# A change to a kernel

A Trainium2 kernel in raw Bass. Each change is traced through the code before it is run; then its result is given, and at the end why.

## The inputs

The reference program's inputs, by name, type and shape:

~~~text
x: float32 [2, 1024, 256]
ctx_1024: float32 [2, 64, 256]
mask_Bx1xSxS2_bk1: bool [2, 1, 1024, 64]
L0_attn_WQ: float32 [16, 16, 256]
L0_attn_WK: float32 [16, 16, 256]
L0_attn_WV: float32 [16, 16, 256]
L0_attn_WO: float32 [16, 256, 16]
L0_xattn_Wq: float32 [256, 256]
L0_xattn_bq: float32 [256]
L0_xattn_Wk: float32 [256, 256]
L0_xattn_bk: float32 [256]
L0_xattn_Wv: float32 [256, 256]
L0_xattn_bv: float32 [256]
L0_xattn_Wo: float32 [256, 256]
L0_xattn_bo: float32 [256]
L0_ffn_input_ids: int32 [2, 128]
L0_ffn_gate_w: float32 [16, 256]
L0_ffn_gate_b: float32 [16]
L0_ffn_w13: float32 [16, 256, 256]
L0_ffn_w2: float32 [16, 256, 128]
L0_ffn_w13_s: float32 [256, 256]
L0_ffn_w2_s: float32 [256, 128]
~~~

## The kernel

This version passes the check below. Parts that the changes do not touch are left out, as marked.

~~~python
from contextlib import ExitStack
import concourse.bass as bass
from concourse import mybir
F32 = mybir.dt.float32
F32R = mybir.dt.float32r
BF16 = mybir.dt.bfloat16
U8 = mybir.dt.uint8
I32 = mybir.dt.int32
U32 = mybir.dt.uint32
ALU = mybir.AluOpType
ACT = mybir.ActivationFunctionType
AX = mybir.AxisListType
P = 128
B, S, D, H, DH = 2, 1024, 256, 16, 16
KC = D // P
T = B * S
NT = T // P
TB = S // P
S2 = 64
E, TOPK, INTER = 16, 4, 128
XR = D + E + TOPK + 1
REGION = T + P
# ... lines 23 to 28 stand in the diff
SCALE = DH ** -0.5
NEG = -1e30
MASKED = -4e15
HG = 4
NG = B * H // HG
GB = H // HG
VW = DH + 1
HS = 32
SPLIT_Q = (0, 1, 2, 0, 1, 0)
SPLIT_K = (0, 0, 0, 1, 1, 2)
KR = len(SPLIT_Q) * DH
# ... lines 40 to 52 stand in the diff
        _w = min(CH, P * (_i + 1) - CH * _c)
        if _w > 0:
            _n = min(HG, CH // _w)
            A_JOBS += [(_i, _c, _w, _h, _n) for _h in range(0, HG, _n)]
NA = len(A_JOBS)
B_JOBS = [(c, j, pr) for c in range(NC) for j in range((c + 1) * CH // P) for pr in range(2)]
# ... lines 59 to 93 left out
def vector_order(g):
# ... lines 95 to 97 left out
    m = out.index(("M", 0))
    early = [s for s in out[:m] if s[0] == "A2"]
# ... lines 100 to 107 stand in the diff
    for step in range(2 * NT + LAGS["I"]):
        for kind, lag in LAGS.items():
# ... lines 110 to 123 left out
        for kind, after, c in SHARED_STEPS:
# ... lines 125 to 130 left out
        for kind, b in (("U", s + 2), ("T", s + 4), ("H", s + 1), ("D", s)):
# ... lines 132 to 134 left out
def build(nc, a, out, qk_parts, l_dram, slots, sums_of, marks):
    with ExitStack() as ctx:
        def sb(name, shape, dt):
            return ctx.enter_context(nc.sbuf_tensor(name, shape, dt))
        def sem(name):
            return ctx.enter_context(nc.semaphore(name))
        def wait(eng, s, value):
            if not isinstance(value, int) or value > 0:
                eng.wait_ge(s, value)
# ... lines 144 to 149 left out
        xT = sb("x_T", [P, KC, T], F32)
# ... lines 151 to 157 left out
        ks = stacks[:, 14336:20480].bitcast(BF16).rearrange("p (u h s) -> p u h s", u=3, h=HG)
        vg_flat = vg[:].rearrange("p u t h v -> p (u t h v)")
# ... lines 160 to 166 stand in the diff
        temps = sb("temps", [P, 6144], F32)
# ... lines 168 to 173 left out
        on_mem = sb("o_norm", [P, NG * S], F32)
# ... lines 175 to 182 left out
        sg = ct[:, 0:1024].rearrange("p (u s) -> p u s", u=2)
# ... lines 184 to 196 stand in the diff
        w_mem = sb("w_o1_xqkv", [P, 2048], F32)
        wo1 = w_mem[:, 0:512].rearrange("p (c n) -> p c n", c=GB // 2)
        wxq, wxk, wxv = (w_mem[:, 512 * i:512 * i + 512].rearrange("p (c n) -> p c n", c=KC) for i in (1, 2, 3))
        used = [0]
# ... lines 201 to 206 stand in the diff
        bk = sb("b_k", [P, 2], F32)
        gw = sb("gate_w", [P, KC, E], F32)
# ... lines 209 to 211 left out
        identf = sb("ident_f", [P, P], F32)
# ... lines 213 to 229 left out
        biased_mem = over_w(NT * (E + TOPK))
# ... lines 231 to 235 left out
        comb = over_w(NT * E).rearrange("p (t e) -> p t e", t=NT)
        mpick = over_w(NT * E // 2).bitcast(BF16).rearrange("p (t e) -> p t e", t=NT)
        msum = over_w(NGR * E // 2).bitcast(BF16).rearrange("p (q e) -> p q e", q=NGR)
        mtile = over_w(E)
        vrow = over_w(GMAX * E).rearrange("p (t e) -> p t e", t=GMAX)
        rtop = over_w(NT * 8).rearrange("p (t e) -> p t e", t=NT)
        ridx = over_w(NT * TOPK).bitcast(I32).rearrange("p (t k) -> p t k", t=NT)
# ... lines 243 to 251 stand in the diff
        assert used[0] <= 2048
        brow = onehot[:, E:E + 1]
        ctmp = rtop.rearrange("p t e -> p (t e)")[:, 0:XB4 * E].rearrange("p (u e) -> p u e", u=XB4)
        later = rtop.rearrange("p t e -> p (t e)")[:, XB4 * E:XB4 * (E + TOPK)].rearrange("p (u k) -> p u k", u=XB4)
        place = rtop.rearrange("p t e -> p (t e)")[:, XB4 * (E + TOPK):XB4 * (E + TOPK + 1)]
        above = biased_mem[:, 0:E * E].rearrange("p (e i) -> p e i", e=E)
        tabrow = picked_mem[0:2, 0:P].bitcast(I32)
        ones = nmx[:].rearrange("p c h i -> p (c h i)").bitcast(BF16)
        slot_base = nm[:].rearrange("p u n -> p (u n)")[:, 0:2 * E].bitcast(BF16)
        earlier = causA
        assert stacks_at == vg_at + 4 * 3072 and temps_at == stacks_at + 4 * 20480
# ... lines 263 to 266 left out
        s13s = nc.alloc_sbuf_tensor_at("s13_split", [P, 2, KC * 2 * INTER], F32R, offset=temps_at + 4 * 4096)
# ... lines 268 to 271 left out
        xs_h = nc.alloc_sbuf_tensor_at("x_high", [P, KC, T], F32R, offset=on_at)
        xs_l = nc.alloc_sbuf_tensor_at("x_low", [P, KC, T], F32R, offset=xT_at)
# ... lines 274 to 278 left out
        ps = ctx.enter_context(nc.psum_tensor("ps", [P, 8, CH], F32))
# ... lines 280 to 294 left out
        l_spread = [sem(f"l_spread{u}") for u in range(2)]
        b_ready, b_exp, pv_done, o_kept, l_moved, l_recip, o_done, vg_ready = (
            sem(n) for n in ("b_ready", "b_exp", "pv_done", "o_kept", "l_moved", "l_recip", "o_done", "vg_ready"))
        y_ready, ln_in, ln_chain, ln_pow, ln_done, xT_ready, xT_kept = (
            sem(n) for n in ("y_ready", "ln_in", "ln_chain", "ln_pow", "ln_done", "xT_ready", "xT_kept"))
        kv_ready, kv_kept, mask_ready, xq_ready, xq_kept = (
            sem(n) for n in ("kv_ready", "kv_kept", "mask_ready", "xq_ready", "xq_kept"))
        xs_ready, xs_max, xs_sub, xp_exp, xpT_ready, xpT_kept, xo_recip, xo_norm, xoT_ready = (
# ... lines 303 to 309 stand in the diff
        scattered = [sem(f"scattered{q}") for q in range(NGR)]
        tab_out, tab_in, rows_in, padded = (sem(n) for n in ("tab_out", "tab_in", "rows_in", "padded"))
        ln_shift = sem("ln_shift")
        w_hi, w_lo, xs_hi, xs_lo, h_hi, h_lo = (sem(n) for n in ("w_hi", "w_lo", "xs_hi", "xs_lo", "h_hi", "h_lo"))
        g_ready, g_silu, h_done, moe_y, y_added = (
            sem(n) for n in ("g_ready", "g_silu", "h_done", "moe_y", "y_added"))
        xb_in = [sem(f"block_in{u}") for u in range(XB)]
        xb_T, xb_hi, xb_lo, gu_ready, gu_silu, hb_done, hb_T, hb_hi, hb_lo, yb_ready, c_ready = (
# ... lines 318 to 324 stand in the diff
        V_BANKS = (6, 7, 6, 7, 6, 2, 3, 4)
        QK = [(b, o, t) for b in range(B) for o in range(2) for t in range(2)]
# ... lines 327 to 339 left out
        P1_DVE += [_tail[2]] + _tail[:2] + _tail[3:]
# ... lines 341 to 347 stand in the diff
            return (1, b // 4 + 1) if b % 4 == 3 else (0, b + 1 - (b + 1) // 4)
        KV_TILES = (5, 15)
# ... lines 350 to 358 left out
        def _(sp):
# ... lines 360 to 434 left out
            for i in range(4):
                some = slice(4 * i, 4 * i + 4)
                sp.dma_start(w13r[:, some, 1], a["w13"][:, some]).then_inc(ld_we[i], 16)
                sp.dma_start(w2r[:, some, 1], a["w2"][:, some]).then_inc(ld_we[i], 16)
            sp.dma_start(consts, a["consts"]).then_inc(ld_const, 16)
# ... lines 440 to 443 left out
            sp.wait_ge(o_scaled, NG)
# ... lines 445 to 469 stand in the diff
                if b % XB4 == 0:
                    upto = min(b + XB4, NBK)
                    _, four = nc.values_load_multi_w_load_instructions(
                        tabrow[1:2, b:upto], engines=[mybir.EngineType.SP], min_val=0, max_val=ROWS - P,
# ... lines 474 to 481 stand in the diff
                                 sums_of[0:TOPK * T].rearrange("(k p j) d -> p k j d", k=TOPK, p=P)
# ... lines 483 to 488 left out
        def _(pool):
# ... lines 490 to 549 left out
            def w_low(e):
                pool.wait_ge(w_hi, 2 * e + 2)
                for raw, high, low in zip(raw_of(e), part_of(e, 0), part_of(e, 1)):
# ... lines 553 to 559 stand in the diff
                power(t)
# ... lines 561 to 565 left out
            for kind, n in XO:
# ... lines 567 to 577 left out
                if kind == "C":
                    q, t, k = n
                    if (t, k) == (FIRST[q], 0):
                        pool.wait_ge(r_index, q + 1)
                        pool.wait_ge(r_comb, q + 1)
                        pool.wait_ge(ln_done, NT + FIRST[q + 1])
                    pool.indirect_dma_start(
                        slots, bass.IndirectOffsetOnAxis(ridx[:, t, k:k + 1].bitcast(U32), 0),
                        xe[:, t, :], None).then_inc(scattered[q], 16)
            for b in range(NBK):
# ... lines 588 to 594 stand in the diff
                act.wait_ge(qk_ready, n + 1)
# ... lines 596 to 598 left out
                nc.scalar.activation(parts[:, n % 2, 0, :], src, ACT.Copy).then_inc(part_a, 1)
# ... lines 600 to 650 left out
            def shared(c):
                act.wait_ge(g_ready, c + 1)
                wait(act, h_done, c - 1)
                nc.scalar.activation(sg[:, c % 2, :], ps[:, c % 2, :], ACT.Silu).then_inc(g_silu, 1)
                act.wait_ge(h_done, c + 1)
                wait(act, moe_y, c - 1)
                if c == 0:
                    act.wait_ge(xo_ready, 2 * NT)
                if c == 1:
                    act.wait_ge(y_ready, 2 * NT)
                nc.scalar.activation(hs[c % 2][:, 0], hT[:, c % 2, :], ACT.Copy).then_inc(h_hi, 1)
            def x_high(c):
                act.wait_ge(xT_kept, NT + 4 * c + 4)
# ... lines 664 to 669 stand in the diff
                    if n >= 2:
# ... lines 671 to 690 left out
                if kind == "X":
                    act.wait_ge(xT_ready, NT + n + 1)
                    nc.scalar.activation(xT[:, :, P * n:P * n + P],
                                         ps[:, 7, 0:D].rearrange("p (c s) -> p c s", c=KC),
                                         ACT.Copy).then_inc(xT_kept, 1)
                if kind == "L":
                    act.wait_ge(r_logit, n + 1)
                    size = GROUPS[n]
                    nc.scalar.activation(score[:, FIRST[n]:FIRST[n + 1], :],
                                         ps[:, 7, D:D + size * E].rearrange("p (t e) -> p t e", t=size),
                                         ACT.Exp, scale=-1.0).then_inc(r_kept, 1)
                    for c in CHUNKS_OF[n]:
# ... lines 703 to 715 stand in the diff
                    if b >= 3:
                        act.wait_ge(gu_ready, b - 2)
                    else:
                        act.wait_ge(g_ready, 4)
                    nc.scalar.activation(xsp[b % 3][:, 0].rearrange("p k s -> p (k s)"), ps[:, b % 2, 0:D],
                                         ACT.Copy).then_inc(xb_hi, 1)
# ... lines 722 to 728 left out
                if kind == "H":
# ... lines 730 to 732 left out
                    else:
                        act.wait_ge(moe_y, 4)
                    nc.scalar.activation(hsp[:, b % 3, 0], ps[:, 4 + b % 2, 0:P], ACT.Copy).then_inc(hb_hi, 1)
# ... lines 736 to 744 stand in the diff
                wait(act, ln_shift, NT + c)
# ... lines 746 to 751 left out
        def _(dve):
# ... lines 753 to 756 left out
            def group(g, order):
                for kind, n in order:
                    if kind in ("A", "A2"):
# ... lines 760 to 764 left out
                        nc.vector.tensor_reduce(nmx[:, c, h0:h0 + nh, i],
                                                ps[:, A_BANKS[n % 3], 0:w * nh].rearrange("p (h k) -> p h k", h=nh),
                                                axis=AX.X, op=ALU.max, negate=True).then_inc(a_max, 1)
# ... lines 768 to 836 left out
            for t in range(NT + 1):
                if KV_TILES[0] <= t < KV_TILES[1]:
                    span = KV_TILES[1] - KV_TILES[0]
                    at = t - KV_TILES[0]
# ... lines 841 to 859 left out
            def link(instruction, n=1):
                instruction.then_inc(r_chain, 1)
                steps[0] += n
                dve.wait_ge(r_chain, steps[0])
            def norm_shift(n, slot):
# ... lines 865 to 870 stand in the diff
                    dve.wait_ge(filled, 12)
                dve.wait_ge(r_kept, q + 1)
# ... lines 873 to 909 left out
            def slot_rows(q):
# ... lines 911 to 914 left out
                link(nc.vector.tensor_tensor(vrow[:, 0:size], rank, mpick[:, tiles], ALU.mult))
# ... lines 916 to 948 stand in the diff
                dve.wait_ge(r_logit, GROUP_OF[c][-1] + 1)
                nc.vector.tensor_tensor(xs_l[:, :, CH * c:CH * c + CH], xT[:, :, CH * c:CH * c + CH],
                                        xs_h[:, :, CH * c:CH * c + CH], ALU.subtract).then_inc(xs_lo, 1)
            def shared(c):
                dve.wait_ge(g_silu, c + 1)
                wait(dve, h_hi, c - 1)
                wait(dve, h_lo, c - 1)
                nc.vector.tensor_tensor(hT[:, c % 2, :], ps[:, 2 + c % 2, :], sg[:, c % 2, :],
                                        ALU.mult).then_inc(h_done, 1)
                dve.wait_ge(h_hi, c + 1)
                wait(dve, moe_y, c - 1)
                nc.vector.tensor_tensor(hs[c % 2][:, 1], hT[:, c % 2, :], hs[c % 2][:, 0],
                                        ALU.subtract).then_inc(h_lo, 1)
            def add_shared(c):
                dve.wait_ge(moe_y, c + 1)
                for q in GROUP_OF[c]:
                    dve.wait_ge(scattered[q], 16 * TOPK * GROUPS[q])
                for i in range(4):
                    t = 4 * c + i
                    nc.vector.tensor_tensor(x[:, t, :], y_of(c, i), x[:, t, :], ALU.add).then_inc(y_added, 1)
            for kind, n in XO:
# ... lines 970 to 1002 left out
                if kind == "I":
# ... lines 1004 to 1022 stand in the diff
                at, blocks = XB4 * g % XB, slice(XB4 * g, XB4 * g + n)
                link(nc.vector.tensor_tensor(ctmp[:, 0:n], xblk[:, at:at + n, D:D + E], ohb[:, blocks, 0:E], ALU.mult))
                link(nc.vector.reduce_sum(cblk[:, blocks], ctmp[:, 0:n], axis=AX.X))
                link(nc.vector.tensor_tensor(later[:, 0:n], xblk[:, at:at + n, D + E:D + E + TOPK],
                                             own[:, blocks].unsqueeze(2).to_broadcast([P, n, TOPK]), ALU.is_gt))
# ... lines 1028 to 1035 stand in the diff
                    if b >= 3:
                        dve.wait_ge(gu_ready, b - 2)
                    nc.vector.tensor_tensor(xsp[b % 3][:, 1].rearrange("p k s -> p (k s)"), ps[:, b % 2, 0:D],
                                            xsp[b % 3][:, 0].rearrange("p k s -> p (k s)"),
# ... lines 1040 to 1045 stand in the diff
                        dve.wait_ge(hb_T, b - 2)
                    else:
                        dve.wait_ge(h_hi, 4)
                        dve.wait_ge(h_lo, 4)
                    nc.vector.tensor_tensor(hblk[:, b % 3, :], ps[:, 2 + b % 2, INTER:2 * INTER], gsil[:, b % 3, :],
                                            ALU.mult).then_inc(hb_done, 1)
                if kind == "H":
                    dve.wait_ge(hb_hi, b + 1)
                    nc.vector.tensor_tensor(hsp[:, b % 3, 1], ps[:, 4 + b % 2, 0:P], hsp[:, b % 3, 0],
                                            ALU.subtract).then_inc(hb_lo, 1)
# ... lines 1056 to 1064 stand in the diff
                dve.wait_ge(ld_acc[c], 32)
                dve.wait_ge(y_added, 4 * c + 4)
                nc.vector.tensor_tensor(x[:, tiles], x[:, tiles], accb[:, 0, tiles], ALU.add).then_inc(acc_in, 1)
# ... lines 1068 to 1104 left out
        def _(pe):
# ... lines 1106 to 1220 left out
            for t in range(NT + 4):
# ... lines 1222 to 1237 left out
                if s >= 0 and s % 4 == 3:
                    pe.wait_ge(xT_kept, s + 1)
                    for o in range(2):
                        if s >= 4:
                            pe.wait_ge(xq_kept, s // 4 * 2 + o - 1)
                        for k in range(KC):
# ... lines 1244 to 1261 stand in the diff
                    for n, (hp, wp) in enumerate(PASSES):
                        last = nc.tensor.matmul(y_of(c, i), hs[c % 2][:, hp, P * i:P * i + P], s2s[:, wp],
                                                start=(i % 2 == 0 and n == 0), stop=(n == 2),
                                                skip_group_check=True)
                last.then_inc(moe_y, 1)
            oT_turned, ranked = [0], [0]
            def ranks(q):
# ... lines 1269 to 1271 left out
                    pe.wait_ge(ld_const, 48)
# ... lines 1273 to 1278 stand in the diff
                for i in range(size - 1):
# ... lines 1280 to 1282 left out
                if q:
                    nc.tensor.matmul(rank, ones, msum[:, q - 1].unsqueeze(1).to_broadcast([P, size, E]),
# ... lines 1285 to 1291 stand in the diff
            pe.wait_ge(ln_in, NT)
            pe.wait_ge(xT_kept, NT)
            pe.wait_ge(kv_kept, 20)
# ... lines 1295 to 1297 left out
            for kind, n in XO:
# ... lines 1299 to 1314 left out
                if kind == "V":
# ... lines 1316 to 1319 left out
                    for r in range(4):
                        at = 2 * VW * (4 * o + r)
# ... lines 1322 to 1348 left out
                if kind == "L":
                    pe.wait_ge(xT_kept, NT + FIRST[n + 1])
                    pe.wait_ge(xT_kept, NT + tiles)
                    logits = n + 1
                    for t in range(FIRST[n], FIRST[n + 1]):
                        at = D + E * (t - FIRST[n])
                        for k in range(KC):
                            last = nc.tensor.matmul(ps[:, 7, at:at + E], xT[:, k, P * t:P * t + P],
# ... lines 1357 to 1374 stand in the diff
            for kind, b in BLOCKS:
                if kind == "T":
                    pe.wait_ge(xb_in[b % XB], 16 * (b // XB + 1))
# ... lines 1378 to 1388 stand in the diff
                            tabrow[0:1, b:upto], engines=[mybir.EngineType.PE], min_val=0, max_val=E - 1,
                            skip_runtime_bounds_check_because="clamped by VectorE")
                        expert.update(zip(range(b, upto), four))
                if kind == "U":
# ... lines 1393 to 1398 stand in the diff
                            last = nc.tensor.matmul(ps[:, 2 + b % 2, 0:D], xsp[b % 3][:, xp, k, :],
                                                    w13s[:, bass.ds(expert[b], 1), wp, at:at + 2 * INTER],
                                                    start=(k == 0 and n == 0), stop=(k == KC - 1 and n == 2))
                    last.then_inc(gu_ready, 1)
                if kind == "H":
                    pe.wait_ge(hb_done, b + 1)
                    if b >= 2:
# ... lines 1406 to 1411 stand in the diff
                    if b >= 2:
# ... lines 1413 to 1415 left out
                    else:
                        pe.wait_ge(xT_kept, 2 * NT)
                        pe.wait_ge(r_kept, NGR)
# ... lines 1419 to 1436 left out
def kernel(**inputs):
# ... lines 1438 to 1467 left out
    row, col = np.arange(P)[:, None], np.arange(P)[None, :]
# ... lines 1469 to 1473 left out
    base[0], base[1], base[2] = T * np.arange(E), P * np.arange(E), 1
    data["slot_base"] = base.reshape(P, 4 * E).astype(bf)
# ... lines 1476 to 1482 stand in the diff
    nc = bacc.Bacc("TRN2", target_bir_lowering=False, num_devices=1)
# ... lines 1484 to 1491 left out
    slots = nc.dram_tensor("expert_slots", (ROWS, XR), F32, kind="Internal").ap()
    sums_of = nc.dram_tensor("expert_outputs", (TOPK * T + (2 * E - 1) * P, D), F32, kind="Internal").ap()
    marks = nc.dram_tensor("block_marks", (NBK + 1, E + 1), F32, kind="Internal").ap()
# ... lines 1495 to 1498 left out
~~~

## The check

Each version is built for the chip and then run in the instruction-level simulator with its race detector on. The run must end, and the outputs must be finite and agree with the reference within bounds. A version can fail by a data race, a semaphore race, a deadlock, NaN or inf, wrong values, a read of memory that it has not written, or a refusal by the build. The simulator fills memory that was never written with NaN and refuses most reads of bytes that still belong to an earlier tile. The race detector takes semaphore waits and drains, with what follows from them, as order. Queue order serves between TensorE's matmuls and transposes, except in the row-tile case below; on another engine it does not order a compute instruction's write after an earlier compute instruction's read, whatever the distance. It also counts as data races, when nothing orders them, two engines on one PSUM bank and 32-partition quadrant, reads included; two matmuls from different row tiles of one tiling mode into one bank and quadrant; and two Pool instructions in which different Q7 cores both read or both write the same 16 partitions, the cores being counted from each operand's start partition. A wait on an engine's compute instruction covers its earlier compute instructions. Most reads of SBUF or PSUM bytes last written under another tensor's name are refused, padding included.

## Change 1, to the kernel above

~~~diff
--- before.py
+++ after.py
@@ -23,6 +23,7 @@
 ROWS = E * REGION + (E - 1) * P
 NBK = T * TOPK // P + E - 1
 XB, XB4 = 8, 4
+YB = 8
 PASSES = ((0, 0), (0, 1), (1, 0))
 ROUTE_SCALE = 2.5
 EPS = 1e-5
@@ -40,13 +41,16 @@
 KM = KR + 3
 CH = 512
 NC = S // CH
-GROUPS = (4, 4, 4, 2, 1, 1)
+GROUPS = (2, 4, 2, 2, 2, 2, 2)
 NGR = len(GROUPS)
 FIRST = [sum(GROUPS[:q]) for q in range(NGR + 1)]
 GMAX = max(GROUPS)
 CHUNKS_OF = [[c for c in range(T // CH) if FIRST[q] < 4 * c + 4 <= FIRST[q + 1]] for q in range(NGR)]
 GROUP_OF = [[q for q in range(NGR) if FIRST[q] < 4 * c + 4 and FIRST[q + 1] > 4 * c] for c in range(T // CH)]
 PIECES = 3
+EARLY = 5
+NB1 = 32
+assert -(-(FIRST[EARLY] * P * TOPK - E * (P - 1)) // P) >= NB1
 A_JOBS = []
 for _i in range(TB):
     for _c in range(NC):
@@ -100,8 +104,9 @@
     return [s for s in out[:m] if s[0] != "A2"] + [out[m]] + early + out[m + 1:]
 LAGS = {"S": 0, "T": 2, "V": 4, "N": 4, "P": 5, "O": 5, "Y": 6, "Z": 7, "X": 8, "L": 9, "R": 9, "M": 10, "Q": 10,
         "W": 11, "K": 12, "I": 12}
-SHARED_STEPS = (("G", 3, 0), ("G", 5, 1), ("E", 5, 0), ("E", 7, 1), ("D", 7, 0), ("A", 8, 0), ("G", 9, 2), ("D", 9, 1),
-                ("E", 10, 2), ("A", 10, 1), ("D", 11, 2), ("A", 12, 2))
+SHARED_STEPS = (("G", 3, 0), ("G", 4, 1), ("G", 4, 2), ("G", 5, 3), ("E", 5, 0), ("B", 5, 0), ("E", 6, 1), ("D", 6, 0),
+                ("U", 7, 0), ("D", 7, 1), ("A", 7, 0), ("A", 8, 1), ("G", 8, 4), ("G", 9, 5), ("E", 10, 2), ("G", 10, 6),
+                ("G", 10, 7), ("D", 11, 2), ("E", 11, 3), ("A", 11, 2))
 def x_order():
     out, waiting = [], []
     ends = {2 * FIRST[q + 1] - 1: q for q in range(NGR)}
@@ -160,7 +165,8 @@
         kbd = vg_flat[:, 0:2048].rearrange("p (o b h k) -> p o b h k", o=2, b=B, h=8)
         vbd = vg_flat[:, 2048:2048 + B * H * VW].rearrange("p (b r v) -> p b r v", b=B, r=8)
         xblk = vg_flat[:, 0:XB * XR].rearrange("p (u n) -> p u n", u=XB)
-        consts = vg_flat[:, 2730:2730 + 306]
+        consts = vg_flat[:, 2730:2730 + 306 + E]
+        c127 = vg_flat[:, 3036:3036 + E]
         c128, bcol, b128, erow = consts[:, 0:16], consts[:, 16:17], consts[:, 17:18], consts[:, 18:34]
         tri = consts[:, 34:290].rearrange("p (e f) -> p e f", e=E)
         numbers = consts[:, 290:306]
@@ -184,13 +190,13 @@
         hT = ct[:, 1024:2048].rearrange("p (u s) -> p u s", u=2)
         gsil = ct[:, 0:384].rearrange("p (u s) -> p u s", u=3)
         hblk = ct[:, 1024:1408].rearrange("p (u s) -> p u s", u=3)
-        yb = on_mem[:, 1024:2048].rearrange("p (u d) -> p u d", u=4)
-        marked = on_mem[:, 2560:2560 + (NBK + 1) * (E + 1)]
-        ohb = marked.rearrange("p (b e) -> p b e", e=E + 1)
+        yb = xT[:].rearrange("p c t -> p (c t)")[:, 0:YB * D].rearrange("p (u d) -> p u d", u=YB)
         wqkv_mem = sb("w_qkv", [P, KC * 3 * D], F32)
         wqkv = wqkv_mem[:, :].rearrange("p (c n) -> p c n", c=KC)
         bv = wqkv_mem[:, 0:D]
         bo = wqkv_mem[:, D:2 * D]
+        marked = wqkv_mem[:, 0:(NBK + 1) * (E + 1)]
+        ohb = marked.rearrange("p (b e) -> p b e", e=E + 1)
         mask_words = wqkv_mem[:, 2 * D:2 * D + NT * S2 // 4].bitcast(mybir.dt.uint32)
         mask8 = mask_words.bitcast(U8).rearrange("p (t k) -> p t k", t=NT)
         mask = wqkv_mem[:, 3 * D:3 * D + NT * S2 // 2].bitcast(BF16).rearrange("p (t k) -> p t k", t=NT)
@@ -201,6 +207,7 @@
         def over_w(words):
             used[0] += words
             return w_mem[:, used[0] - words:used[0]]
+        kept_y = [sb("shared_y", [P, 4, D], F32)[:], on_mem[:, 2560:3584].rearrange("p (t d) -> p t d", t=4)]
         wxo = sb("w_xo", [P, KC, D], F32)
         ctxT = sb("ctx_T", [P, KC, B, 2, S2], F32)
         bq = sb("b_q", [P, 2], F32)
@@ -243,9 +250,10 @@
         prow = over_w(E).bitcast(I32)
         nblk, endb, gcol, gend = over_w(E), over_w(E), over_w(E + 1), over_w(E)
         bexp, bfirst = over_w(1), over_w(1)
-        bcol_kept = over_w(1)
+        bcol_kept, bused = over_w(1), over_w(1)
         tabF = over_w(2)
         onehot = over_w(E + 1)
+        used_e = over_w(E)
         own = sb("own_row", [P, NBK + 1], F32)[:]
         cblk = over_w(NBK + 1)
         idxs = over_w(NBK + 1).bitcast(I32)
@@ -303,7 +311,7 @@
             sem(n) for n in ("xs_ready", "xs_max", "xs_sub", "xp_exp", "xpT_ready", "xpT_kept", "xo_recip", "xo_norm",
                              "xoT_ready"))
         xo_ready, xo_kept, bo_added = sem("xo_ready"), sem("xo_kept"), sem("bo_added")
-        r_kept = sem("r_kept")
+        r_kept, y_moved = sem("r_kept"), sem("y_moved")
         r_logit, r_chain = sem("r_logit"), sem("r_chain")
         r_comb, r_rank, r_index, r_ends, r_table, r_turned = (
             sem(n) for n in ("r_comb", "r_rank", "r_index", "r_ends", "r_table", "r_turned"))
@@ -318,7 +326,7 @@
             sem(n) for n in ("xb_T", "xb_hi", "xb_lo", "gu_ready", "gu_silu", "hb_done", "hb_T", "hb_hi", "hb_lo",
                              "yb_ready", "c_ready"))
         yb_kept = [sem(f"yb_kept{u}") for u in range(2)]
-        landed = [sem(f"landed{u}") for u in range(4)]
+        landed = [sem(f"landed{u}") for u in range(YB)]
         ld_acc = [sem(f"ld_acc{c}") for c in range(4)]
         acc_in, acc_sum, ln_root = sem("acc_in"), sem("acc_sum"), sem("ln_root")
         block = ctx.enter_context(nc.Block())
@@ -341,7 +349,7 @@
         XO = x_order()
         BLOCKS = block_steps()
         routed = []
-        PADS_SP = E // 2
+        PADS_AT, LATE_AT, TURN_AT, ADD_AT = 10, 27, 16, 40
         def y_of(c, i):
             return ps[:, c % 2 + 2 * (i // 2), D * (i % 2):D * (i % 2) + D]
         def kept_by(b):
@@ -445,25 +453,42 @@
             sp.dma_start(s13r[:, 1], a["w13"][:, SHARED]).then_inc(ld_ws, 16)
             sp.dma_start(s2r[:, 1], a["w2"][:, SHARED]).then_inc(ld_ws, 16)
             sp.dma_start(slots[E * REGION:ROWS, :], a["pad"][E * P:]).then_inc(padded, 16)
-            sp.wait_ge(r_ends, 1)
-            _, ends = nc.values_load_multi_w_load_instructions(
-                prow[0:1, 0:PADS_SP], engines=[mybir.EngineType.SP], min_val=0, max_val=E * REGION - P,
-                skip_runtime_bounds_check_because="clamped by VectorE")
-            for e in range(PADS_SP):
-                sp.dma_start(slots[bass.ds(ends[e], P), :], a["pad"][P * e:P * e + P]).then_inc(padded, 16)
             sp.wait_ge(r_table, 1)
-            sp.dma_start(marks, onehot[0:NBK + 1]).then_inc(tab_out, 16)
+            sp.dma_start(marks[0:NB1], onehot[0:NB1]).then_inc(tab_out, 16)
+            sp.wait_ge(kv_kept, 20)
+            sp.wait_ge(xs_ready, 2 * NT)
+            sp.wait_ge(bo_added, NT)
+            sp.wait_ge(tab_out, 16)
+            sp.dma_start(marked[:, 0:NB1 * (E + 1)], marks[0:NB1].rearrange("b e -> (b e)").unsqueeze(0)
+                         .to_broadcast([P, NB1 * (E + 1)])).then_inc(rows_in, 16)
             sp.wait_ge(tab_in, 1)
-            sp.wait_ge(padded, 16 * (E + 1))
-            for q in range(NGR):
+            sp.wait_ge(xo_ready, 2 * NT)
+            for q in range(EARLY):
                 sp.wait_ge(scattered[q], 16 * TOPK * GROUPS[q])
-            sp.wait_ge(xo_ready, 2 * NT)
+            ends = []
             for b in range(NBK):
-                if b == XB:
-                    sp.wait_ge(tab_out, 16)
-                    sp.wait_ge(g_ready, 4)
-                    sp.dma_start(marked, marks.rearrange("b e -> (b e)").unsqueeze(0)
-                                 .to_broadcast([P, (NBK + 1) * (E + 1)])).then_inc(rows_in, 16)
+                if b == PADS_AT:
+                    sp.wait_ge(r_ends, 1)
+                    for e in range(0, E, XB4):
+                        _, some = nc.values_load_multi_w_load_instructions(
+                            prow[0:1, e:e + XB4], engines=[mybir.EngineType.SP], min_val=0, max_val=E * REGION - P,
+                            skip_runtime_bounds_check_because="clamped by VectorE")
+                        ends += some
+                if 0 <= b - PADS_AT < E:
+                    e = b - PADS_AT
+                    sp.dma_start(slots[bass.ds(ends[e], P), :], a["pad"][P * e:P * e + P]).then_inc(padded, 16)
+                if b == LATE_AT:
+                    sp.wait_ge(r_table, 2)
+                    sp.dma_start(marks[NB1:NBK + 1], onehot[NB1:NBK + 1]).then_inc(tab_out, 16)
+                if b == LATE_AT + 2:
+                    sp.wait_ge(tab_out, 32)
+                    sp.dma_start(marked[:, NB1 * (E + 1):], marks[NB1:NBK + 1].rearrange("b e -> (b e)").unsqueeze(0)
+                                 .to_broadcast([P, (NBK + 1 - NB1) * (E + 1)])).then_inc(rows_in, 16)
+                if b == NB1:
+                    sp.wait_ge(tab_in, 2)
+                    sp.wait_ge(padded, 16 * (E + 1))
+                    for q in range(EARLY, NGR):
+                        sp.wait_ge(scattered[q], 16 * TOPK * GROUPS[q])
                 if b >= XB:
                     sp.wait_ge(xb_T, b - XB + 1)
                     sp.wait_ge(c_ready, (b - XB) // XB4 + 1)
@@ -474,8 +499,8 @@
                         skip_runtime_bounds_check_because="clamped by VectorE")
                 sp.dma_start(xblk[:, b % XB, :], slots[bass.ds(four[b % XB4], P), :]).then_inc(xb_in[b % XB], 16)
             sp.wait_ge(yb_ready, NBK)
-            for u in range(4):
-                sp.wait_ge(landed[u], 16 * len(range(u, NBK, 4)))
+            for u in range(YB):
+                sp.wait_ge(landed[u], 16 * len(range(u, NBK, YB)))
             for c in range(4):
                 for u in range(2):
                     sp.dma_start(accb[:, 2 * u:2 * u + 2, 4 * c:4 * c + 4, :],
@@ -553,7 +578,7 @@
                     nc.gpsimd.tensor_tensor(low, raw, high, ALU.subtract).then_inc(w_lo, 1)
             def x_low(c):
                 pool.wait_ge(xs_hi, c + 1)
-                pool.wait_ge(r_logit, c + 1)
+                pool.wait_ge(r_logit, GROUP_OF[c][-1] + 1)
                 nc.gpsimd.tensor_tensor(xs_l[:, :, CH * c:CH * c + CH], xT[:, :, CH * c:CH * c + CH],
                                         xs_h[:, :, CH * c:CH * c + CH], ALU.subtract).then_inc(xs_lo, 1)
             for t in range(NT):
@@ -588,7 +613,7 @@
                 u, kept = kept_by(b)
                 pool.wait_ge(yb_kept[u], kept)
                 pool.indirect_dma_start(sums_of, bass.IndirectOffsetOnAxis(idxs[:, b:b + 1].bitcast(U32), 0),
-                                        yb[:, b % 4, :], None).then_inc(landed[b % 4], 16)
+                                        yb[:, b % YB, :], None).then_inc(landed[b % YB], 16)
         @block.scalar
         def _(act):
             def part_a_of(n):
@@ -664,6 +689,11 @@
                 act.wait_ge(xs_ready, 2 * (4 * c + 4))
                 nc.scalar.activation(xs_h[:, :, CH * c:CH * c + CH], xT[:, :, CH * c:CH * c + CH],
                                      ACT.Copy).then_inc(xs_hi, 1)
+            def move_y(c):
+                act.wait_ge(moe_y, c + 1)
+                for u in range(2):
+                    nc.scalar.activation(kept_y[c - 2][:, 2 * u:2 * u + 2].rearrange("p t d -> p (t d)"),
+                                         ps[:, c % 2 + 2 * u, :], ACT.Copy).then_inc(y_moved, 1)
             for kind, n in XO:
                 if kind == "S":
                     act.wait_ge(xs_sub, n + 1)
@@ -703,13 +733,9 @@
                         x_high(c)
                 if kind == "E":
                     shared(n)
-            act.wait_ge(r_ends, 1)
-            _, ends = nc.values_load_multi_w_load_instructions(
-                prow[0:1, PADS_SP:E], engines=[mybir.EngineType.Activation], min_val=0, max_val=E * REGION - P,
-                skip_runtime_bounds_check_because="clamped by VectorE")
-            for e in range(PADS_SP, E):
-                act.dma_start(slots[bass.ds(ends[e - PADS_SP], P), :], a["pad"][P * e:P * e + P]).then_inc(padded, 16)
-            shared(3)
+                if kind == "A" and n >= 2:
+                    move_y(n)
+            move_y(3)
             for kind, b in BLOCKS:
                 if kind == "T":
                     act.wait_ge(xb_T, b + 1)
@@ -736,9 +762,9 @@
                 if kind == "D" and kept_by(b)[0] == 0:
                     act.wait_ge(yb_ready, b + 1)
                     act.wait_ge(c_ready, b // XB4 + 1)
-                    if b >= 4:
-                        act.wait_ge(landed[b % 4], 16 * (b // 4))
-                    nc.scalar.activation(yb[:, b % 4, :], ps[:, 6 + b % 2, 0:D], ACT.Identity,
+                    if b >= YB:
+                        act.wait_ge(landed[b % YB], 16 * (b // YB))
+                    nc.scalar.activation(yb[:, b % YB, :], ps[:, 6 + b % 2, 0:D], ACT.Identity,
                                          scale=cblk[:, b:b + 1]).then_inc(yb_kept[0], 1)
             for c in range(4):
                 act.wait_ge(ln_chain, 3 * LN3_BASE + 9 * c + 9)
@@ -865,6 +891,7 @@
                 dve.wait_ge(ln_pow, n + 1)
                 nc.vector.scalar_tensor_tensor(nmr[:, slot:slot + 1], mv[:, slot, 0:1], -1.0, rstd[:, slot:slot + 1],
                                                ALU.mult, ALU.mult).then_inc(ln_shift, 1)
+            total = mtile
             def route_scores(q):
                 tiles = slice(FIRST[q], FIRST[q + 1])
                 if q == 0:
@@ -916,33 +943,69 @@
                 for i in range(size - 1):
                     nc.vector.max(rtop[:, FIRST[q] + i, :], vrow[:, i, :]).then_inc(r_chain, 1)
                 link(nc.vector.max(rtop[:, end, :], vrow[:, size - 1, :]), size)
+                if q in (EARLY - 1, NGR - 1):
+                    link(nc.vector.tensor_copy(total, ps[:, 5, D + GMAX * E:D + (GMAX + 1) * E]))
                 if q == NGR - 1:
-                    link(nc.vector.tensor_copy(mtile, ps[:, 5, D + GMAX * E:D + (GMAX + 1) * E]))
-                    nc.vector.tensor_tensor(prow, mtile, erow, ALU.add).then_inc(r_ends, 1)
+                    nc.vector.tensor_tensor(prow, total, erow, ALU.add).then_inc(r_ends, 1)
                 link(nc.vector.tensor_scalar(slots_of[:, tiles], rtop[:, tiles, 0:TOPK], -1.0, None, ALU.add))
                 nc.vector.tensor_scalar(ridx[:, tiles, :], rtop[:, tiles, 0:TOPK], -1.0, None,
                                         ALU.add).then_inc(r_index, 1)
-            def block_table():
-                total = mtile
-                dve.wait_ge(r_index, NGR)
+            def count_blocks(limits):
                 link(nc.vector.tensor_tensor(above, total.unsqueeze(2).to_broadcast([P, E, E]),
-                                             c128.unsqueeze(1).to_broadcast([P, E, E]), ALU.is_gt))
+                                             limits.unsqueeze(1).to_broadcast([P, E, E]), ALU.is_gt))
                 link(nc.vector.reduce_sum(nblk, above, axis=AX.X))
+            def ends_of_blocks():
                 link(nc.vector.tensor_tensor(above, nblk.unsqueeze(1).to_broadcast([P, E, E]), tri, ALU.mult))
                 link(nc.vector.reduce_sum(endb, above, axis=AX.X))
+            def experts_of_blocks():
                 link(nc.vector.memset(gcol, 1.0))
                 link(nc.vector.tensor_scalar(gcol[:, 1:E + 1], endb, bcol, None, ALU.is_le))
+                link(nc.vector.tensor_tensor(onehot[:, 0:E], gcol[:, 0:E], gcol[:, 1:E + 1], ALU.subtract))
+                link(nc.vector.tensor_tensor(gend, gcol[:, 1:E + 1], endb, ALU.mult))
+            def rows_of_blocks():
                 link(nc.vector.reduce_sum(bexp, gcol[:, 1:E + 1], axis=AX.X))
-                link(nc.vector.tensor_tensor(gend, gcol[:, 1:E + 1], endb, ALU.mult))
                 link(nc.vector.reduce_max(bfirst, gend, axis=AX.X))
                 link(nc.vector.tensor_scalar(brow, bexp, float(REGION), b128, ALU.mult, ALU.add))
+            def early_table():
+                dve.wait_ge(r_index, EARLY)
+                count_blocks(c127)
+                ends_of_blocks()
+                link(nc.vector.tensor_tensor(gend, endb, nblk, ALU.subtract))
+                link(nc.vector.tensor_scalar(gend, gend, float(NB1), None, ALU.min))
+                link(nc.vector.scalar_tensor_tensor(used_e, endb, float(NB1), gend, ALU.min, ALU.subtract))
+                experts_of_blocks()
+                rows_of_blocks()
                 link(nc.vector.scalar_tensor_tensor(brow, bfirst, -float(P), brow, ALU.mult, ALU.add))
-                link(nc.vector.tensor_scalar(brow, brow, float(ROWS - P), None, ALU.min))
-                link(nc.vector.tensor_copy(tabF[:, 1:2], brow))
+                link(nc.vector.tensor_scalar(tabF[:, 1:2], brow, float(ROWS - P), None, ALU.min))
                 link(nc.vector.tensor_scalar(tabF[:, 0:1], bexp, float(E - 1), None, ALU.min))
-                link(nc.vector.tensor_tensor(onehot[:, 0:E], gcol[:, 0:E], gcol[:, 1:E + 1], ALU.subtract))
                 link(nc.vector.tensor_copy(bcol_kept, bcol))
                 nc.vector.memset(cblk, 0.0).then_inc(r_table, 1)
+            def late_table(part):
+                if part == 0:
+                    dve.wait_ge(r_index, NGR)
+                    count_blocks(c128)
+                if part == 1:
+                    link(nc.vector.tensor_tensor(nblk, nblk, used_e, ALU.subtract))
+                    ends_of_blocks()
+                if part == 2:
+                    dve.wait_ge(tab_out, 16)
+                    link(nc.vector.tensor_scalar(endb, endb, float(NB1), None, ALU.add))
+                    experts_of_blocks()
+                if part == 3:
+                    rows_of_blocks()
+                    link(nc.vector.tensor_scalar(bfirst, bfirst, float(NB1), None, ALU.max))
+                if part == 4:
+                    link(nc.vector.tensor_tensor(gend, onehot[:, 0:E], used_e, ALU.mult))
+                    link(nc.vector.reduce_sum(bused, gend, axis=AX.X))
+                    link(nc.vector.tensor_tensor(bused, bused, bfirst, ALU.subtract))
+                    link(nc.vector.scalar_tensor_tensor(brow, bused, float(P), brow, ALU.mult, ALU.add))
+                if part == 5:
+                    dve.wait_ge(r_turned, 1)
+                    link(nc.vector.tensor_scalar(tabF[:, 1:2], brow, float(ROWS - P), None, ALU.min))
+                    nc.vector.tensor_scalar(tabF[:, 0:1], bexp, float(E - 1), None, ALU.min).then_inc(r_table, 1)
+            def keep_table(blocks, turned, part):
+                dve.wait_ge(r_turned, part + 1)
+                nc.vector.tensor_copy(tabrow[:, blocks], turned[:, blocks]).then_inc(tab_in, 1)
             def x_low(c):
                 dve.wait_ge(xs_hi, c + 1)
                 dve.wait_ge(xs_lo, c)
@@ -1004,19 +1067,21 @@
                     slot_rows(n)
                 if kind == "M":
                     for c in CHUNKS_OF[n]:
-                        if c == 2:
+                        if c >= 2:
                             x_low(c)
                 if kind == "E":
                     shared(n)
-                if kind == "A":
+                if kind == "A" and n < 2:
                     add_shared(n)
-            block_table()
-            x_low(3)
-            dve.wait_ge(r_turned, 1)
-            nc.vector.tensor_copy(tabrow, ps[0:2, 5, 0:P]).then_inc(tab_in, 1)
-            shared(3)
-            add_shared(3)
+                if kind == "B":
+                    early_table()
+                if kind == "U":
+                    keep_table(slice(0, NB1), ps[0:2, 5, 0:P], 0)
             def block_weights(g):
+                if XB4 * g in (0, NB1):
+                    blocks = slice(0, NB1) if g == 0 else slice(NB1, NBK + 1)
+                    dve.wait_ge(rows_in, 16 if g == 0 else 32)
+                    link(nc.vector.tensor_scalar(own[:, blocks], ohb[:, blocks, E], bcol_kept, None, ALU.add))
                 n = min(XB4, NBK - XB4 * g)
                 for b in range(XB4 * g, XB4 * g + n):
                     dve.wait_ge(xb_in[b % XB], 16 * (b // XB + 1))
@@ -1028,8 +1093,11 @@
                 link(nc.vector.reduce_sum(place[:, 0:n], later[:, 0:n], axis=AX.X))
                 nc.vector.scalar_tensor_tensor(idxs[:, blocks], place[:, 0:n], float(T), xblk[:, at:at + n, XR - 1],
                                                ALU.mult, ALU.add).then_inc(c_ready, 1)
-            dve.wait_ge(rows_in, 16)
-            link(nc.vector.tensor_scalar(own, ohb[:, :, E], bcol_kept, None, ALU.add))
+            def add_kept(t):
+                q = max(q for q in range(NGR) if FIRST[q] <= t)
+                dve.wait_ge(scattered[q], 16 * TOPK * GROUPS[q])
+                dve.wait_ge(y_moved, (t - 8) // 2 + 1)
+                nc.vector.tensor_tensor(x[:, t, :], kept_y[t // 4 - 2][:, t % 4, :], x[:, t, :], ALU.add).then_inc(y_added, 1)
             for kind, b in BLOCKS:
                 if kind == "T":
                     dve.wait_ge(xb_hi, b + 1)
@@ -1040,6 +1108,12 @@
                                             ALU.subtract).then_inc(xb_lo, 1)
                     if b % XB4 == XB4 - 1 or b == NBK - 1:
                         block_weights(b // XB4)
+                    if 4 <= b < 10:
+                        late_table(b - 4)
+                    if b == TURN_AT:
+                        keep_table(slice(NB1, NBK), ps[0:2, b % 2, D:D + P], 1)
+                    if b >= ADD_AT and b % 4 == 1 and (b - ADD_AT) // 4 < 8:
+                        add_kept(8 + (b - ADD_AT) // 4)
                 if kind == "U":
                     dve.wait_ge(gu_silu, b + 1)
                     if b >= 3:
@@ -1056,9 +1130,9 @@
                 if kind == "D" and kept_by(b)[0] == 1:
                     dve.wait_ge(yb_ready, b + 1)
                     dve.wait_ge(c_ready, b // XB4 + 1)
-                    if b >= 4:
-                        dve.wait_ge(landed[b % 4], 16 * (b // 4))
-                    nc.vector.tensor_scalar(yb[:, b % 4, :], ps[:, 7, 0:D], cblk[:, b:b + 1], None,
+                    if b >= YB:
+                        dve.wait_ge(landed[b % YB], 16 * (b // YB))
+                    nc.vector.tensor_scalar(yb[:, b % YB, :], ps[:, 7, 0:D], cblk[:, b:b + 1], None,
                                             ALU.mult).then_inc(yb_kept[1], 1)
             def add_blocks(c):
                 tiles = slice(4 * c, 4 * c + 4)
@@ -1244,18 +1318,23 @@
                             last = nc.tensor.matmul(ps[:, 6 + o, :], wxq[:, k, P * o:P * o + P],
                                                     xT[:, k, P * (s - 3):P * (s + 1)], start=(k == 0), stop=(k == KC - 1))
                         last.then_inc(xq_ready, 1)
-            def project(c):
-                wait(pe, y_added, 4 * (c - 1))
+            def project(c, part):
+                if c < 2 and part == 0:
+                    pe.wait_ge(xs_sub, 2 * NT - 1 + c)
+                if c < 2 and part == 1:
+                    pe.wait_ge(xpT_kept, 2 * NT - 1 + c)
+                if c >= 2:
+                    pe.wait_ge(y_added, 4 * (c - 1))
                 pe.wait_ge(w_lo, 2 * E + 2)
                 pe.wait_ge(xs_lo, c + 1)
-                for part in range(2):
-                    for k in range(KC):
-                        for n, (wp, xp) in enumerate(PASSES):
-                            at = 2 * INTER * k + P * part
-                            last = nc.tensor.matmul(ps[:, 2 * part + c % 2, :], s13s[:, wp, at:at + P],
-                                                    (xs_l if xp else xs_h)[:, k, CH * c:CH * c + CH],
-                                                    start=(k == 0 and n == 0), stop=(k == KC - 1 and n == 2))
-                last.then_inc(g_ready, 1)
+                for k in range(KC):
+                    for n, (wp, xp) in enumerate(PASSES):
+                        at = 2 * INTER * k + P * part
+                        last = nc.tensor.matmul(ps[:, 2 * part + c % 2, :], s13s[:, wp, at:at + P],
+                                                (xs_l if xp else xs_h)[:, k, CH * c:CH * c + CH],
+                                                start=(k == 0 and n == 0), stop=(k == KC - 1 and n == 2))
+                if part:
+                    last.then_inc(g_ready, 1)
             def down(c):
                 pe.wait_ge(h_lo, c + 1)
                 for i in range(4):
@@ -1273,6 +1352,8 @@
                 else:
                     pe.wait_ge(r_index, q)
                 pe.wait_ge(xo_kept, oT_turned[0])
+                if q >= EARLY:
+                    pe.wait_ge(tab_in, 1)
                 size, first = GROUPS[q], FIRST[q]
                 rank = ps[:, 5, D:D + size * E].rearrange("p (t e) -> p t e", t=size)
                 nc.tensor.matmul(rank, earlier[:], mpick[:, first:first + size], start=True, stop=False)
@@ -1285,7 +1366,7 @@
                                      start=False, stop=False)
                 last = nc.tensor.matmul(rank, ones, slot_base[:, 0:size * E].rearrange("p (t e) -> p t e", t=size),
                                         start=False, stop=True)
-                if q == NGR - 1:
+                if q in (EARLY - 1, NGR - 1):
                     last = nc.tensor.matmul(ps[:, 5, D + GMAX * E:D + (GMAX + 1) * E], ones, msum[:, q], start=True,
                                             stop=True)
                 last.then_inc(r_rank, 1)
@@ -1357,18 +1438,16 @@
                                                     gw[:, k, :], start=(k == 0), stop=(k == KC - 1))
                     last.then_inc(r_logit, 1)
                 if kind == "G":
-                    if n < 2:
-                        pe.wait_ge(xs_sub, 2 * NT)
-                        pe.wait_ge(xpT_kept, 2 * NT - 1 + n)
-                    project(n)
+                    project(n // 2, n % 2)
+                if kind == "U":
+                    pe.wait_ge(r_table, 1)
+                    pe.wait_ge(xo_kept, oT_turned[0])
+                    pe.wait_ge(r_index, ranked[0])
+                    nc.tensor.transpose(ps[0:2, 5, 0:P], tabF, identf[:]).then_inc(r_turned, 1)
                 if kind == "D":
                     down(n)
                 if kind == "K":
                     ranks(n)
-            pe.wait_ge(r_table, 1)
-            pe.wait_ge(r_index, NGR)
-            nc.tensor.transpose(ps[0:2, 5, 0:P], tabF, identf[:]).then_inc(r_turned, 1)
-            project(3)
             down(3)
             expert = {}
             pe.wait_ge(tab_in, 1)
@@ -1378,11 +1457,16 @@
                     if b >= 2:
                         pe.wait_ge(xb_lo, b - 1)
                     else:
-                        pe.wait_ge(y_added, 12 + 4 * b)
+                        pe.wait_ge(y_moved, 2 * b + 1)
+                    if b in (NB1, TURN_AT + 2):
+                        pe.wait_ge(tab_in, 2)
                     for k in range(KC):
                         last = nc.tensor.transpose(ps[:, b % 2, P * k:P * k + P], xblk[:, b % XB, P * k:P * k + P],
                                                    identf[:])
                     last.then_inc(xb_T, 1)
+                    if b == TURN_AT:
+                        pe.wait_ge(r_table, 2)
+                        nc.tensor.transpose(ps[0:2, b % 2, D:D + P], tabF, identf[:]).then_inc(r_turned, 1)
                     if b % XB4 == 0:
                         upto = min(b + XB4, NBK)
                         _, four = nc.values_load_multi_w_load_instructions(
@@ -1393,6 +1477,8 @@
                     pe.wait_ge(xb_lo, b + 1)
                     if b >= 2:
                         pe.wait_ge(hb_done, b - 1)
+                    else:
+                        pe.wait_ge(y_moved, 2 * b + 2)
                     for k in range(KC):
                         for n, (wp, xp) in enumerate(PASSES):
                             at = 2 * INTER * k
@@ -1406,6 +1492,8 @@
                         pe.wait_ge(hb_lo, b - 1)
                     elif b == 0:
                         pe.wait_ge(xo_norm, NT)
+                    else:
+                        pe.wait_ge(r_index, NGR)
                     nc.tensor.transpose(ps[:, 4 + b % 2, 0:P], hblk[:, b % 3, :], identf[:]).then_inc(hb_T, 1)
                 if kind == "D":
                     pe.wait_ge(hb_lo, b + 1)
@@ -1476,7 +1564,8 @@
     lower = (np.arange(E)[None, :] <= np.arange(E)[:, None]).reshape(-1)
     data["consts"] = np.concatenate([np.broadcast_to(P * np.arange(E), (P, E)), row, P * row,
                                      np.broadcast_to(REGION * np.arange(E), (P, E)),
-                                     np.broadcast_to(lower, (P, E * E)), NT * row + np.arange(NT)[None, :]], axis=1).astype(np.float32)
+                                     np.broadcast_to(lower, (P, E * E)), NT * row + np.arange(NT)[None, :],
+                                     np.broadcast_to(P * np.arange(E) + P - 1, (P, E))], axis=1).astype(np.float32)
     data["pad"] = np.concatenate([np.zeros(((2 * E - 1) * P, XR - 1)),
                                   TOPK * T + np.arange((2 * E - 1) * P)[:, None]], axis=1).astype(np.float32)
     data["hm"] = (row // DH == np.arange(8)[None, :]).astype(np.float32)
~~~

### Trace

1. The diff, in order.
 - Constants: `YB = 8`; `GROUPS` goes from six groups to seven; `EARLY = 5`; `NB1 = 32`.
 - `SHARED_STEPS`: half projects (G 0..7), new kinds B and U.
 - Buffers: `consts` gains 16 columns (`c127`); `yb` moves to `xT`; `marked` moves to `wqkv_mem`; new `kept_y`, `bused`, `used_e`.
 - Semaphores: `y_moved` is new; `landed` becomes 8 semaphores.
 - SP: the marks table in two parts, pads issued inside the block loop.
 - Pool: `x_low` wait, `yb` index.
 - ACT: `move_y`, no pads, `yb` index.
 - DVE: early and late tables, `keep_table`, `add_kept`.
 - PE: half projects, `ranks` wait on `tab_in`, U transpose in bank 5, a second `tabF` transpose in bank `b % 2` at b = 16, new waits on `y_moved`.
 - Host: `consts` is 322 wide.

2. Sizes. NBK = 2048*4/128 + 15 = 79. FIRST = 0,2,6,8,10,12,14,16. The assert takes 12*128*4 - 16*127 = 4112, which over 128 rounds up to 33, at least 32. `c127` ends at 3052 of 3072 words, and `xblk` ends at 8*277 = 2216, below 2730. `marked` takes 80*17 = 1360 of the 1536 words of `wqkv_mem`. The host column `P*e + P - 1` matches `c127`.

3. `marked` over `bv`, `bo` and the masks. The early load writes words 0:544. SP first waits `kv_kept` 20, `xs_ready` 32 and `bo_added` 16, which cover the named readers of biases and mask. The late load writes 544:1360 after those same waits. Other views of `wqkv_mem` may stand in left-out lines.

4. `yb` in `xT` words 0:2048 lies over half 0 of `xs_l`. The first `yb` write waits `yb_ready`, incremented by PE after all its projects, so the readers of `xs_l` are done. Reuse waits `landed[b % YB]` at `16 * (b // YB)`: for b = 8 that is 16 on `landed[0]`. For b = 78, slot 6, it is 144, the nine earlier uses 6..70. This holds.

5. `kept_y[1]` is on_mem 2560:3584, inside `xs_h` (words 0:4096). `move_y(3)` waits `moe_y` 4, and `down(3)` follows `project(3, 1)` through g, h and `h_lo`. The reads of `xs_h` are therefore over. It is written and read under `o_norm`, so the name agrees.

6. Could the shared steps deadlock? The lines that place them are left out. The loop ends at step 43 and the old list holds ("A", 12, 2), so step 31 + after fits. Group 4 reaches I at 23+12 = 35; B is at 36, U at 38, and K of group 5 at 27+12 = 39. `ranks(5)` waits `tab_in` 1, which DVE gives at U, after PE's own U. No cycle shows in the printed order.

7. Early table scratch. `above` covers biased_mem 0:256 while group 5 has passed R at step 36. Whether a later step still reads those words is in left-out lines. `tabrow` covers columns 0:128 of `picked_mem`, whose layout is also unseen. Neither is guessed at.

8. Semaphores shared by two increments. `tab_out`: the second DMA at b = 27 waits `r_table` 2, given after DVE's wait for 16. `rows_in`: the second DMA, at b = 29, follows `c_ready`, which DVE gives after its wait for 16. `padded` is waited for only at its total, 17*16. `onehot` is rewritten in part 2 behind `tab_out` 16, and `tabF` in part 5 behind `r_turned` 1. These are ordered.

9. `add_kept`: ADD_AT = 40, so b = 41, 45, ..., 69 give tiles 8..15, and b = 73 gives index 8 and is excluded. Eight increments bring `y_added` to 16. `y_moved` (t-8)//2 + 1 runs 1..4. Banks at the block start: T(0) writes bank 0 after `y_moved` 1, T(1) bank 1 after 3, U(0) bank 2 after 2, and U(1) bank 3 after 4. `move_y` fills in the order bank 0, 2, 1, 3, so each wait matches.

10. Second turn, b = 16 on PE. The lines are:
 - `nc.tensor.transpose(ps[:, b % 2, P * k:P * k + P], ...)` for k = 0, 1, then `last.then_inc(xb_T, 1)`, bringing `xb_T` to 17;
 - `pe.wait_ge(r_table, 2)`;
 - `nc.tensor.transpose(ps[0:2, b % 2, D:D + P], tabF, identf[:])`.
 The last one writes partitions 0:2 of bank 0, columns 256:384, quadrant 0.

11. What reads bank 0 then? ACT at T(16) does `act.wait_ge(xb_T, b + 1)`, that is 17, and then copies `ps[:, b % 2, 0:D]` into `xsp[1]`. That is bank 0, all partitions, quadrant 0 included. `xb_T` reaches 17 on the k = 1 transpose, before the `tabF` one. Is there a wait that keeps ACT behind the later transpose? ACT needs `xb_T` 17 and, for b >= 3, `gu_ready` 14, both reached without it. Does PE wait for ACT or DVE before it? Its only wait is `r_table` 2, given by DVE's `late_table(5)` at T(9). The `xb_lo` 15 wait before the block covers block 14, not block 16.

12. DVE's `ps[:, b % 2, 0:D]` subtract at T(16) waits for `xb_hi` 17 and reads bank 0 before `keep_table` waits `r_turned` 2. It too is unordered with PE's write. Disjoint columns do not help: the Trainium skill's PSUM page says a different address in the same bank and quadrant still collides, TensorE write against ScalarE or VectorE reads included. The check counts this as a data race.

13. Remaining places. `keep_table` reads after its own `r_turned` 2, and T(18), which reuses bank 0, waits `xb_lo` 17 and `tab_in` 2, so the later side is ordered. SP waits `tab_in` 2 and all the scatters before b = 32. The 4 KiB of `kept_y[0]` and the `over_w` total cannot be summed from the printed lines.

14. Weighing. The unordered pair of steps 10 to 12 rests on fully printed lines and is present on every schedule: PE's turn of `tabF` in bank 0 against ACT's copy of block 16. The scratch overlaps of step 7 are only possible. The forecast is a race report on PSUM bank 0.

Verdict before the run: it fails with a data race (chance of passing: 8 in 100).

### Result

The version failed with a data race.

~~~text
PsumBankConflict: PSUM bank conflict (core 0): Activation READ(ps) and the earlier PE WRITE(ps) both use PSUM bank 0, partitions 0-31, and nothing orders them: the earlier instruction is PE instruction #2318 and engine Activation is only synchronized with PE instructions through #2317.
Prior Instruction I-11491 :  PE Matmult wait:S[r_table]>=2 out=[dt.float32@ps_set+256:[[4096, 2], [1, 128]]] in=[dt.float32@ident_f_set:[[128, 128], [1, 128]], dt.float32@w_o1_xqkv_set+1853:[[2048, 128], [1, 2]]] start_tensor_calc=True stop_tensor_calc=True is_transpose=True tile_size=(128, 32) tile_position=(0, 0)  update:S[r_turned]++1
Current Instruction I-3578 : ACT Activation wait:S[gu_ready]>=14 out=[dt.float32r@block_x1_63_set:[[512, 128], [1, 256]]] in=[dt.float32@ps_set:[[4096, 128], [1, 256]], 0, 1, 0] func=ActivationFunctionType.Copy  update:S[xb_hi]++1
~~~

## Trying a fix

Steps 10 to 12 found this. PE #2318 is the `tabF` turn, writing partitions 0:2 of bank 0 at offset 256; ACT's copy of block 16 reads that bank, ordered only through #2317, the `xb_T` transpose. Turning before the block's transposes lets `xb_T` 17 cover both readers.

~~~diff
--- before.py
+++ after.py
@@ -1461,11 +1461,11 @@
                     if b in (NB1, TURN_AT + 2):
                         pe.wait_ge(tab_in, 2)
+                    if b == TURN_AT:
+                        pe.wait_ge(r_table, 2)
+                        nc.tensor.transpose(ps[0:2, b % 2, D:D + P], tabF, identf[:]).then_inc(r_turned, 1)
                     for k in range(KC):
                         last = nc.tensor.transpose(ps[:, b % 2, P * k:P * k + P], xblk[:, b % XB, P * k:P * k + P],
                                                    identf[:])
                     last.then_inc(xb_T, 1)
-                    if b == TURN_AT:
-                        pe.wait_ge(r_table, 2)
-                        nc.tensor.transpose(ps[0:2, b % 2, D:D + P], tabF, identf[:]).then_inc(r_turned, 1)
                     if b % XB4 == 0:
                         upto = min(b + XB4, NBK)
~~~

`xb_lo` 15 frees bank 0 before the turn, and `xb_T` 17 now follows it. DVE reaches `keep_table` after `xb_hi` 17, so its read is ordered after ACT's; T(18) waits `tab_in` 2. `r_table` 2 comes from DVE's T(9), so no cycle arises. The counts stay the same. The remaining risk is a fault after block 16, such as the late table or left-out buffer overlaps, which the first run never reached. Chance of passing: 77 in 100.

The patched version gave wrong values.

~~~text
output 0 (2, 1024, 256): relative error 1.078e-01 (under 2e-2 is asked for); farthest at (1, 554, 172): 1.4975863695144653 for -0.9907594323158264
~~~

### A second try, on top of the first

The first fault is gone: no race is reported and the run ends. A fault it hid now shows. Output row 554 of batch 1 is token 1578, likely tile 12, in group 5 (tiles 12, 13). Group 5 passes "R" at step 27 + 9 = 36; "B" follows there, while its "Q" is at 37 and "W" at 38. `early_table()` fills `above`, words 0:256 of `biased_mem`. At 16 or 20 words a tile, tile 12 starts at 192 or 240, inside them, so its scores are likely overwritten before the pick. Waits on one engine keep this free of races. The change moved the table between groups; before, it followed all. The early table needs other scratch: `shared_y` has it, unused until `move_y(2)`. The late table runs after all routing and keeps `above`.

~~~diff
--- before.py
+++ after.py
@@ -264,4 +264,5 @@
         place = rtop.rearrange("p t e -> p (t e)")[:, XB4 * (E + TOPK):XB4 * (E + TOPK + 1)]
         above = biased_mem[:, 0:E * E].rearrange("p (e i) -> p e i", e=E)
+        above_early = kept_y[0][:, 0, 0:E * E].rearrange("p (e i) -> p e i", e=E)
         tabrow = picked_mem[0:2, 0:P].bitcast(I32)
         ones = nmx[:].rearrange("p c h i -> p (c h i)").bitcast(BF16)
@@ -951,9 +952,9 @@
                 nc.vector.tensor_scalar(ridx[:, tiles, :], rtop[:, tiles, 0:TOPK], -1.0, None,
                                         ALU.add).then_inc(r_index, 1)
-            def count_blocks(limits):
+            def count_blocks(limits, above=above):
                 link(nc.vector.tensor_tensor(above, total.unsqueeze(2).to_broadcast([P, E, E]),
                                              limits.unsqueeze(1).to_broadcast([P, E, E]), ALU.is_gt))
                 link(nc.vector.reduce_sum(nblk, above, axis=AX.X))
-            def ends_of_blocks():
+            def ends_of_blocks(above=above):
                 link(nc.vector.tensor_tensor(above, nblk.unsqueeze(1).to_broadcast([P, E, E]), tri, ALU.mult))
                 link(nc.vector.reduce_sum(endb, above, axis=AX.X))
@@ -969,6 +970,6 @@
             def early_table():
                 dve.wait_ge(r_index, EARLY)
-                count_blocks(c127)
-                ends_of_blocks()
+                count_blocks(c127, above_early)
+                ends_of_blocks(above_early)
                 link(nc.vector.tensor_tensor(gend, endb, nblk, ALU.subtract))
                 link(nc.vector.tensor_scalar(gend, gend, float(NB1), None, ALU.min))
~~~

`early_table()` no longer writes `biased_mem`, so group 5 keeps its scores. ACT's first write of `shared_y` waits `moe_y` 3, which follows `h_lo` 3, given by DVE after "B"; the new use is ordered. 256 words fit one row of `kept_y[0]`, and no space is added. The doubt is in the left-out lines: `mtile` or `picked_mem` may also be shared between the early table and groups 5 and 6. Chance of passing: 80 in 100.

The patched version passed the check.

The passing run confirms both moves together, and only in the simulator; the patched version was not run on a chip. Each run changed one thing, so the wrong values went with the move out of `biased_mem`. Which lines read group 5's scores is left out, so that part of the cause is a guess that the run supports. The patch cures both faults. Block 16's transposes now wait for `r_table` 2, which DVE gives at T(9), before the `xb_lo` 15 that they wait for anyway. The first try was wrong to put the late table after block 16: its parts run on DVE at T(4) to T(9), and the first run had passed them when PE's turn got its `r_table` 2.

## Why change 1 failed

The rule that decides the race, in the check and in the Trainium skill's PSUM page, goes by bank and 32-partition quadrant, so disjoint columns do not help. The earlier kernel turned the table once, in bank 5, before the block loop, where no block's columns were waiting to be copied.

The second fault has another rule. Scratch laid over a buffer is safe only while the words that it covers hold no value still to be read. A race detector checks order, and DVE's writes that follow its waits are ordered even where they destroy a value that is still wanted. The earlier kernel built its one table after the whole routing of all groups, so `above` lay over dead words. An early table, built between two groups, has no such cover. The runs bear this out, though the lines that read the scores are left out.

A chip would be exposed too: that page measures a TensorE write against a ScalarE read, disjoint columns included, as raising `PSUM_COLLISION`, with the colliding reads mostly wrong. This kernel on a chip is not run.

The trace in hindsight. The forecast of a race was right, and steps 10 and 11 decided it. Step 12 adds DVE's subtract as a second unordered reader. The message does not name it, and the patched version orders it through `xb_hi`, which ACT gives after its wait for `xb_T` 17. Step 6 rests on left-out placing lines, and the block 16 race shows that the run got past the early table and its turn. Step 7's doubt about `above` over `biased_mem` was well placed: with the race mended the values were wrong, and moving that scratch alone mended them. Its doubt about `tabrow` did not show in the passing run. Step 14 weighed the overlaps as only possible, yet one of them was a second fault.

To carry over. When a TensorE write is added to a PSUM bank that other engines are reading, check for each reader in the same quadrants that it waits for that write, or that the write waits for it; disjoint columns give no protection. When work moves earlier, check again that the words of its scratch hold no value still to be read: a race detector does not report a wanted value that is overwritten in order.
